# A change to a kernel

A Trainium2 kernel in raw Bass. Each change is traced through the code before it is run; then its result is given, and at the end why.

## The inputs

From the reference program:

~~~python
kernel_name = 'mk_adaln_ffn_d2_seqx_r4_fc2c5a'
~~~

The reference program's inputs, by name, type and shape:

~~~text
x: float32 [128, 64, 256]
cond_1024: float32 [128, 256]
L0_cond_W: float32 [256, 512]
L0_cond_b: float32 [256]
L0_cond_alpha: float32 [256]
L0_ffn_clip_x: float32 [1]
L0_ffn_clip_down: float32 [1]
L0_ffn_w_gate: float32 [704, 256]
L0_ffn_w_up: float32 [704, 256]
L0_ffn_w_down: float32 [256, 704]
L1_cond_w_q: float32 [256, 256]
L1_cond_b_q: float32 [256]
L1_cond_w_k: float32 [256, 256]
L1_cond_b_k: float32 [256]
L1_cond_w_v: float32 [256, 256]
L1_cond_b_v: float32 [256]
L1_cond_w_o: float32 [256, 256]
L1_cond_b_o: float32 [256]
L1_cond_w_f1: float32 [256, 1024]
L1_cond_b_f1: float32 [1024]
L1_cond_w_f2: float32 [1024, 256]
L1_cond_b_f2: float32 [256]
L1_cond_w_ada: float32 [256, 1536]
L1_cond_b_ada: float32 [1536]
L1_ffn_weight: float32 [256, 256]
L1_ffn_bias: float32 [256]
~~~

## The kernel

This version passes the check below. Parts that the changes do not touch are left out, as marked.

~~~python
import math
from contextlib import ExitStack
import numpy as np
import concourse.bass as bass
from concourse import mybir
F32 = mybir.dt.float32
BF16 = mybir.dt.bfloat16
I32 = mybir.dt.int32
I8 = mybir.dt.int8
F8 = mybir.dt.float8e4
ALU = mybir.AluOpType
ACT = mybir.ActivationFunctionType
AX = mybir.AxisListType
P = 128
B, T, D = 128, 64, 256
C = D // P
ROWS = B * T
INNER = 704
IC = -(-INNER // P)
# ... lines 20 to 23 left out
NG = 16
GR = ROWS // NG
GT = GR // P
GB = GR // T
BLK = 32
NBLK = D // BLK
EPAIRS = GB // 2
# ... lines 31 to 41 left out
TO_HEADS = _beta(HD / 2, 0.5) / _beta(D / 2, 0.5)
FROM_HEADS = 1.0 / TO_HEADS
# ... lines 44 to 474 left out
def hidden(nc, dr, k):
    ctx = ExitStack()
    with ctx:
# ... lines 478 to 600 left out
        def _(act):
# ... lines 602 to 611 left out
            for g in range(NG):
                for j in range(IC):
# ... lines 614 to 618 left out
                    if j in BY_POOL:
                        if g >= 1:
                            act.wait_ge(pool_hid, (g - 1) * len(BY_POOL) + BY_POOL.index(j) + 1)
                        nc.scalar.activation(up[:, BY_POOL.index(j), :], pu[n % NB][:, :], ACT.Copy,
                                             scale=k["wxscale"][:, IC + j:IC + j + 1]).then_inc(up_ready, 1)
# ... lines 624 to 778 left out
                    sp.dma_start(steps(k["x_dram"], order[n - 1]), xout[:, (n - 1) % 3, :, :]).then_inc(x_stored[(n - 1) % 3], 16)
            sp.wait_ge(xout_ready, 2 * NG)
            sp.dma_start(steps(k["x_dram"], order[NG - 1]), xout[:, (NG - 1) % 3, :, :]).then_inc(x_stored[(NG - 1) % 3], 16)
# ... lines 782 to 937 left out
class NormScales:
# ... lines 939 to 993 left out
    def vector_norm(self, dve):
        nc, k, t = self.nc, self.k, self.v
        mean, scale, shift = k["mv"][:, self.cols, 0], k["ln"][:, self.cols, 0], k["ln"][:, self.cols, 1]
# ... lines 997 to 1001 left out
def row_group(ap, g):
    return ap.rearrange("b t d -> (b t) d")[bass.ds(g * GR, GR), :].rearrange("(j p) d -> p j d", p=P)
# ... lines 1004 to 1022 left out
class MlpTiles:
# ... lines 1024 to 1026 left out
        self.scb, self.shb, self.gb = tiles["scb"], tiles["shb"], tiles["gb"]
        self.ut, self.y2, self.x2 = tiles["ut"], tiles["y2"], tiles["x2"]
        self.q0, self.xd, self.xdt = tiles["q0"], tiles["xd"], tiles["xdt"]
        self.xin, self.res = tiles["xin"], tiles["res"]
        self.first, self.parts, self.ones, self.eps2 = tiles["first"], tiles["parts"], tiles["ones"], tiles["eps2"]
        self.bmax, self.brec, self.junk, self.sc = tiles["bmax"], tiles["brec"], tiles["junk"], tiles["sc"]
        self.fT, self.fW, self.fM = tiles["fT"], tiles["fW"], tiles["fM"]
        self.S = {n: t[:, :] for n, t in self.sc.items()}
    def x1_row(self, g, j):
        return self.k["x1"][:, g * GT + j, :]
MLP_SMALL = ("un2", "lu", "ru", "su", "quad", "q2", "lq", "rq", "s1", "yn2", "ly", "ry", "sy", "sy2", "an2", "am2", "xa",
# ... lines 1038 to 1044 left out
class MlpOnPool:
    def __init__(self, nc, pool, k, z, s, t):
        self.nc, self.pool, self.k, self.z, self.s, self.t = nc, pool, k, z, s, t
    def clip_u(self, g):
# ... lines 1049 to 1059 left out
    def scaled_norms(self, g):
        pool, S, s = self.pool, self.z.S, self.s
        pool.wait_ge(s["sy_ready"], g + 1)
        pool.tensor_tensor(S["sy2"], S["sy"], S["sy"], ALU.mult).then_inc(s["pool_sy"], 1)
        pool.wait_ge(s["pool_sy"], g + 1)
        pool.wait_ge(s["an_ready"], (g + 1) * GT)
        if g >= 1:
            pool.wait_ge(s["act_tail"], 8 * (g - 1) + 1)
        pool.tensor_tensor(S["am2"], S["sy2"], S["an2"], ALU.mult).then_inc(s["am_ready"], 1)
# ... lines 1069 to 1080 left out
    def gate_step(self, g):
        pool, S, s, sq = self.pool, self.z.S, self.s, self.k["sq"]
        ps = Small(self.nc, Chain(pool, s["pool_gate"], 8 * g))
        pool.wait_ge(s["pool_pre"], 4 * (g + 1))
        if g >= 1:
            pool.wait_ge(s["pool_top"], g)
            pool.wait_ge(s["mob_ready"], g)
        pool.wait_ge(s["act_tail"], 8 * g + 6)
        ps.tt(S["th"], S["om"], S["inv"], ALU.mult)
        ps.tt(S["den"], sq[:, g * GT:(g + 1) * GT, 0], S["th"], ALU.mult)
        ps.tt(S["den"], S["den"], S["xs"], ALU.add)
        ps.tt(S["den"], S["den"], S["th"], ALU.mult)
        ps.c.wait()
        pool.tensor_scalar(S["den"], S["den"], 1.0, EPS, ALU.add, ALU.max).then_inc(s["den_ready"], 1)
        ps.c.add(pool.tensor_tensor(S["top"], S["xs"], S["th"], ALU.add))
        ps.c.add(pool.tensor_tensor(S["k"], S["w"], S["th"], ALU.mult))
        ps.tt(S["top"], S["top"], S["th"], ALU.mult)
        ps.ts(S["top"], S["top"], 1.0, 1.0, ALU.mult, ALU.add)
        assert ps.c.n == 8
# ... lines 1100 to 1107 left out
        pool.tensor_tensor(S["A"], S["top"], S["iden"], ALU.mult).then_inc(s["pool_top"], 1)
# ... lines 1109 to 1119 left out
        pool.tensor_tensor(self.blocks(z.q0), self.blocks(z.x2), self.spread(z.brec), ALU.mult, saturate=False).then_inc(s["v_ready"], 1)
# ... lines 1121 to 1130 left out
class MlpOnTensor:
    def __init__(self, nc, pe, k, z, s, t):
        self.nc, self.pe, self.k, self.z, self.s, self.t = nc, pe, k, z, s, t
    def turn_u(self, g):
# ... lines 1135 to 1180 left out
class MlpOnScalar:
    def __init__(self, nc, act, k, z, s, t):
        self.nc, self.act, self.k, self.z, self.s, self.t = nc, act, k, z, s, t
    def norms_u(self, g):
# ... lines 1185 to 1219 left out
    def norms_a(self, g):
# ... lines 1221 to 1228 left out
    def tanh_parts(self, g):
# ... lines 1230 to 1241 left out
    def inverse(self, g):
# ... lines 1243 to 1250 left out
    def scaled_u(self, g):
# ... lines 1252 to 1255 left out
    def turned_u(self, g):
# ... lines 1257 to 1264 left out
    def scaled_a(self, g):
# ... lines 1266 to 1279 left out
class MlpOnVector:
# ... lines 1281 to 1298 left out
    def modulate(self, g):
# ... lines 1300 to 1318 left out
    def outer(self, g):
# ... lines 1320 to 1332 left out
        for j in range(GT):
            nc.vector.scalar_tensor_tensor(z.y2[:, j, :], z.fW[:, j, 0:D], z.sc["s1"][:, j:j + 1], k["b2"][:, :], ALU.mult, ALU.add).then_inc(s["y2_ready"], 1)
    def gated(self, g):
        nc, dve, z, s = self.nc, self.dve, self.z, self.s
        dve.wait_ge(s["y2_ready"], (g + 1) * GT)
        dve.wait_ge(s["gb_loaded"], (g + 1) * 32)
        if g >= 2:
            dve.wait_ge(s["x2_ready"], (g - 1) * GT)
        nc.vector.tensor_tensor(z.a[g % 2], z.y2, z.gb, ALU.mult).then_inc(s["a_ready"], 1)
    def gate_sums(self, g):
        nc, dve, z, s = self.nc, self.dve, self.z, self.s
        dve.wait_ge(s["a_ready"], g + 1)
        for j in range(GT):
# ... lines 1346 to 1349 left out
            nc.vector.tensor_tensor_reduce(out=z.junk[3], in0=z.a[g % 2][:, j, :], in1=z.x1_row(g, j), scale=2.0, scalar=0.0,
                                           op0=ALU.mult, op1=ALU.add, accum_out=z.sc["xa"][:, j:j + 1]).then_inc(s["xa_ready"], 1)
    def moved(self, g):
        nc, dve, z, s = self.nc, self.dve, self.z, self.s
        if g >= 1:
            dve.wait_ge(s["v_ready"], g)
        elif self.t:
            dve.wait_ge(self.t["qbd_loaded"], NG * 64)
        dve.wait_ge(s["pool_top"], g + 1)
        for j in range(GT):
            dve.wait_ge(s["ab_ready"], g * GT + j + 1)
            nc.vector.scalar_tensor_tensor(z.x2[:, j, :], z.x1_row(g, j), z.sc["A"][:, j:j + 1], z.a[g % 2][:, j, :], ALU.mult, ALU.add).then_inc(s["x2_ready"], 1)
# ... lines 1362 to 1374 left out
    def result(self, g):
        nc, dve, z, s = self.nc, self.dve, self.z, self.s
        for h in range(2):
            dve.wait_ge(s["mx_ready"], 2 * g + h + 1)
            if h == 0:
# ... lines 1380 to 1382 left out
                elif self.t:
                    dve.wait_ge(self.t["score_ready"], NG * EPAIRS)
            nc.vector.tensor_tensor(z.res[:, 2 * h:2 * h + 2, :], z.fM[:, h * 512:(h + 1) * 512].rearrange("p (j d) -> p j d", j=2),
                                    z.xin[:, 2 * h:2 * h + 2, :], ALU.add).then_inc(s["res_ready"], 1)
    def norm(self, g):
# ... lines 1388 to 1402 left out
    def shift(self, g):
# ... lines 1404 to 1408 left out
def attention_mlp(nc, dr, k, out):
    ctx = ExitStack()
    with ctx:
# ... lines 1412 to 1430 left out
        ot = m.sb("ot", [P, C, GB, T])
        yo = m.sb("yo", [P, GT, D])
        a = m.sb("a", [P, GT, D])
        gb = m.sb("gb", [P, GT, D])
        xb = m.sb("xb", [P, GT, D])
# ... lines 1436 to 1438 left out
        junk4 = m.sb("junk4", [P, D], BF16)
# ... lines 1440 to 1446 left out
        sc = {n: m.sb("s_" + n, [P, GT]) for n in ("un2", "lu", "ru", "su", "yn2", "ly", "ry", "sy", "sy2", "an2", "am2", "xa", "la", "rn", "n", "e", "l1", "inv", "ld", "iden",
# ... lines 1448 to 1450 left out
        fB = m.ps("fB", [P, 1024])
# ... lines 1452 to 1479 left out
        z = MlpTiles(k, u=(u[:, :, :], xf[:, :, :]), a=(rows4(flat_y, GT * D), rows4(flat_y, 2 * GT * D)), scb=scb[:, :, :], shb=shb[:, :, :],
                     gb=rows4(flat_ysq, 0), ut=ut[:, :, :], y2=rows4(flat_y, 0), x2=rows4(flat_qt, 0), q0=flat_qk[:, 0:GT * D // 4].bitcast(F8).rearrange("p (j d) -> p j d", d=D),
# ... lines 1482 to 1486 left out
                     sc={n: m.sb("z_" + n, [P, GT]) for n in MLP_SMALL}, fT=fA, fW=bank, fM=fB)
# ... lines 1488 to 1494 left out
        def once(stage, g):
            if 0 <= g < NG and (stage.__func__, g) not in issued:
                issued.add((stage.__func__, g))
                stage(g)
# ... lines 1499 to 1504 left out
        def x1_row(g, j):
            return k["x1"][:, g * GT + j, :]
# ... lines 1507 to 1509 left out
        def _(sp):
            def load(g):
                sp.dma_start(xf[:, :, :], row_group(k["x_dram"], g)).then_inc(s["xf_loaded"], 16)
# ... lines 1513 to 1525 left out
            def second_rows(dst, part, g, loaded):
                for h in range(2):
                    sp.dma_start(dst[h * T:(h + 1) * T, :, :], gate_rows(k["g_dram"][ADA_ROWS.index(part)], g, h)).then_inc(zs[loaded], 16)
            def second_scale(g):
                sp.wait_ge(*((zs["um_ready"], g) if g else (s["um_ready"], NG)))
                second_rows(z.scb, 4, g, "sc_loaded")
            def second_shift(g):
                sp.wait_ge(*((zs["u_ready"], g) if g else (s["u_ready"], NG)))
                second_rows(z.shb, 3, g, "sh_loaded")
            def second_gate(g):
                sp.wait_ge(zs["a_ready"], g)
                second_rows(z.gb, 5, g, "gb_loaded")
            def stored_rows(g):
                sp.wait_ge(zs["res_ready"], (g + 1) * C)
                sp.dma_start(row_group(out, g), z.res).then_inc(zs["stored"], 16)
                if g + 1 < NG:
                    sp.dma_start(z.xin, row_group(k["x_dram"], g + 1)).then_inc(zs["xin_loaded"], 16)
            following(1)
            for i in range(NG + 1):
                head, front, mid, tail = stages(i)
# ... lines 1546 to 1560 stand in the diff
                    sp.wait_ge(s["qts_ready"], (i + 1) * C)
                    if i == 0:
                        sp.wait_ge(s["zero_ready"], 1)
# ... lines 1564 to 1574 stand in the diff
                    second_gate(i - 1)
                if 2 <= i + 1 < NG:
                    second_scale(i + 1)
                if 2 <= i + 1 < NG:
                    second_shift(i + 1)
# ... lines 1580 to 1583 left out
        def _(pool):
# ... lines 1585 to 1593 left out
            pool.memset(sc["e"][:, 0:1], 0.0).then_inc(s["const_ready"], 1)
            second = MlpOnPool(nc, pool, k, z, zs, s)
            def norm(n):
# ... lines 1597 to 1601 left out
            def shift(g):
# ... lines 1603 to 1605 left out
            def clip_u(g):
                pool.wait_ge(s["act_u"], 2 * (g + 1))
                if g >= 1:
                    pool.wait_ge(s["y_ready"], g * GT)
                pool.tensor_scalar(S["su"], S["ru"], CLIP, 1.0, ALU.mult, ALU.min).then_inc(s["su_ready"], 1)
            def scaled_y(i):
                pool.wait_ge(s["act_y"], 2 * i)
                if i >= 2:
                    pool.wait_ge(s["mob_ready"], i - 1)
                pool.tensor_scalar(S["sy"], S["ry"], CLIP, 1.0, ALU.mult, ALU.min).then_inc(s["sy_ready"], 1)
            def scaled_norms(g):
                ps = Small(nc, Chain(pool, s["pool_tail"], g * 13))
                pool.wait_ge(s["sy_ready"], g + 1)
                ps.tt(S["sy2"], S["sy"], S["sy"], ALU.mult)
                pool.wait_ge(s["an_ready"], (g + 1) * GT)
                if g >= 1:
                    pool.wait_ge(s["act_tail"], 8 * g - 2)
                ps.tt(S["am2"], S["sy2"], S["an2"], ALU.mult, s["am_ready"])
            def gate_step(i):
                g = i - 2
                ps = Small(nc, Chain(pool, s["pool_tail"], g * 13 + 1))
                pool.wait_ge(s["act_tail"], 8 * g + 6)
                pool.wait_ge(s["xa_ready"], (g + 1) * GT)
                ps.ts(S["num"], S["e"], -1.0, 1.0, ALU.mult, ALU.add)
                ps.tt(S["th"], S["num"], S["inv"], ALU.mult)
                ps.tt(S["k"], S["th"], S["rn"], ALU.mult)
                ps.tt(S["th"], S["th"], S["th"], ALU.mult)
                ps.tt(S["k"], S["k"], S["sy"], ALU.mult)
                ps.tt(S["num"], S["k"], S["xa"], ALU.mult)
                ps.ts(S["num"], S["num"], 2.0, 1.0, ALU.mult, ALU.add)
                ps.tt(S["den"], k["sq"][:, g * GT:(g + 1) * GT, 0], S["th"], ALU.mult)
                ps.tt(S["den"], S["den"], S["num"], ALU.add)
                ps.c.wait()
                pool.tensor_scalar(S["den"], S["den"], EPS, 0.0, ALU.max, ALU.add).then_inc(s["den_ready"], 1)
                ps.tt(S["num"], S["num"], S["th"], ALU.add)
                ps.tt(S["k"], S["k"], k["sq"][:, g * GT:(g + 1) * GT, 1], ALU.mult)
                ps.c.wait()
                pool.wait_ge(s["act_tail"], 8 * g + 8)
                ps.tt(S["A"], S["num"], S["iden"], ALU.mult)
                ps.tt(S["B"], S["k"], S["iden"], ALU.mult, s["mob_ready"])
                assert ps.c.n == 12
            for t in (vbd[:, :, :, :, :], qbd[:, :, :, :]):
                start.do(pool.memset(t, 0.0))
            start.do(pool.memset(headsum[:, :], 0.0))
            start.do(pool.memset(headsum[0:T, 0:HD], 1.0))
# ... lines 1651 to 1657 stand in the diff
                if tail:
                    scaled_y(i - 1)
                    scaled_norms(i - 2)
                if head:
                    shift(i + 1)
                if tail:
                    gate_step(i)
                if front:
                    pool.wait_ge(s["fac_ready"], i + 1)
                    if i >= 1:
                        pool.wait_ge(s["qkt_ready"], i * 2 * C)
                    for j in range(GT // 2):
# ... lines 1670 to 1683 stand in the diff
                once(second.clip_u, i)
                once(second.prepared, i - 2)
# ... lines 1686 to 1692 stand in the diff
        @block.tensor
        def _(pe):
            second = MlpOnTensor(nc, pe, k, z, zs, s)
            def turn_x(g):
                pe.wait_ge(s["u_ready"], g + 1)
                if g >= 1:
                    pe.wait_ge(s["y_ready"], g * GT - 1)
# ... lines 1700 to 1703 left out
            def turn(i):
                head, front, mid, tail = stages(i)
                def scores(n):
                    if n == 0:
                        pe.wait_ge(s["qbd_loaded"], i * (4 * 16))
                        pe.wait_ge(s["kpar_ready"], i * (2 * C))
                    else:
                        pe.wait_ge(s["exp_ready"], (i - 1) * EPAIRS + n)
                    for e in (2 * n, 2 * n + 1):
                        for c in range(C):
                            for r in range(2):
                                rows, at = slice(r * T, (r + 1) * T), (e % 2 * C + c) * 2 * T
                                last = nc.tensor.matmul(bk[r][:, at:at + 2 * T], kpar[rows, c, e, :, :].rearrange("p a t -> p (a t)"),
                                                        qbd[rows, c, 2 * r:2 * r + 2, e * T:(e + 1) * T], start=True, stop=True)
                    last.then_inc(s["score_ready"], 1)
                def values(n):
                    if n == 0:
                        pe.wait_ge(s["vbd_ready"], i * 4)
                    if n >= 2:
                        pe.wait_ge(s["o_ready"], (i - 1) * EPAIRS + n - 1)
                    pe.wait_ge(s["exp_ready"], (i - 1) * EPAIRS + n + 1)
                    for h in range(2):
                        for c in range(C):
                            for q in range(4):
                                x = h * C + c
                                nc.tensor.matmul(bk[2 + n % 2][VW * q:VW * (q + 1), x * T:(x + 1) * T], vbd[:, n, h, 4 * c + q, :],
                                                 pt_pairs[n % 2][:, q // 2, x, q % 2, :], start=True, stop=True)
                    for q in range(4):
                        last = nc.tensor.matmul(bk[2 + n % 2][VW * q:VW * (q + 1), VALS:2 * VALS], headsum[:, :],
                                                pt_pairs[n % 2][:, q // 2, :, q % 2, :], start=True, stop=True)
                    last.then_inc(s["pv_ready"], 1)
                def products(j):
                    if j == 0:
                        pe.wait_ge(s["ut_ready"], (i + 1) * C)
                    if j == 1 and i >= 2:
                        pe.wait_ge(s["yo_ready"], (i - 1) * C)
                    if j >= 2:
                        pe.wait_ge(s["y_ready"], i * GT + (j - 1))
                    dst = (fA, fB)[j % 2]
                    for w0, w1 in ((0, 512), (512, QKV)):
                        for c in range(C):
# ... lines 1745 to 1750 stand in the diff
                    scores(0)
                if front:
                    products(1)
                if mid:
                    values(0)
                if front:
                    products(2)
                if mid:
                    scores(1)
                if front:
                    products(3)
                def turn_qk(half):
                    for j in range(GT):
# ... lines 1764 to 1766 left out
                            pe.wait_ge(s["qk_dve"], i * (GT // 2) + j - GT // 2 + 1)
                        for b in (2 * half, 2 * half + 1):
# ... lines 1769 to 1789 stand in the diff
                    values(2)
                    out_product(0)
                    out_product(1)
                    values(3)
                if front:
                    if mid:
                        pe.wait_ge(s["exp_ready"], i * EPAIRS)
                    turn_qk(0)
                if mid:
                    out_product(2)
                if front:
                    if mid:
                        pe.wait_ge(s["o_ready"], i * EPAIRS)
# ... lines 1803 to 1815 left out
        def _(act):
# ... lines 1817 to 1822 left out
            def squares_u(g):
                act.wait_ge(s["u_ready"], g + 1)
                for j in range(GT):
                    if g >= 1 or j:
                        act.wait_ge(s["un_ready"], g * GT + j)
                    nc.scalar.activation(junk1[:, :], u[:, j, :], ACT.Square, accum_out=sc["un2"][:, j:j + 1]).then_inc(s["un_ready"], 1)
            def turned_u(g):
# ... lines 1830 to 1834 left out
            def norms_u(g):
# ... lines 1836 to 1841 left out
            def turn(i):
                head, front, mid, tail = stages(i)
                def squares_yo(i):
                    for j in range(GT):
                        act.wait_ge(s["yo_ready"], (i - 1) * C + (j // 2 + 1))
                        if i >= 2 or j:
                            act.wait_ge(s["yn_ready"], (i - 1) * GT + j)
                        nc.scalar.activation(junk2[:, :], yo[:, j, :], ACT.Square, accum_out=sc["yn2"][:, j:j + 1]).then_inc(s["yn_ready"], 1)
                    cy = Chain(act, s["act_y"], 2 * (i - 1))
                    act.wait_ge(s["yn_ready"], i * GT)
                    if i >= 2:
                        act.wait_ge(s["sy_ready"], i - 1)
                    cy.do(nc.scalar.activation(S["ly"], S["yn2"], ACT.Ln, bias=eps2[:, 0:1]))
                    cy.add(nc.scalar.activation(S["ry"], S["ly"], ACT.Exp, scale=-0.5))
                def square_y(j):
                    act.wait_ge(s["y_ready"], i * GT + (j + 1))
                    if i >= 1 or j >= 2:
                        act.wait_ge(s["hs_ready"], i * GT + (j - 1))
                    nc.scalar.activation(ysq[:, j % 2, :], y[:, j, :], ACT.Square).then_inc(s["ysq_ready"], 1)
                def exponentials(n):
                    act.wait_ge(s["score_ready"], (i - 1) * EPAIRS + (n + 1))
                    if n >= 2:
                        act.wait_ge(s["pv_ready"], (i - 1) * EPAIRS + (n - 1))
                    nc.scalar.activation(pt[n % 2], bank[:, 0:2, :].rearrange("p r n -> p (r n)"), ACT.Exp, scale=1.0 / math.sqrt(HD)).then_inc(s["exp_ready"], 1)
                def inverse_sums(n):
                    act.wait_ge(s["pv_ready"], (i - 1) * EPAIRS + (n + 1))
                    nc.scalar.activation(rden[:, n, :], bk[2 + n % 2][:, VALS:2 * VALS], ACT.Ln).then_inc(s["dln_ready"], 1)
                    act.wait_ge(s["dln_ready"], (i - 1) * EPAIRS + (n + 1))
                    nc.scalar.activation(rden[:, n, :], rden[:, n, :], ACT.Exp, scale=-1.0).then_inc(s["rden_ready"], 1)
                g = i - 2
                c = Chain(act, s["act_tail"], 8 * g)
                def norms_a():
                    for j in range(GT):
                        if j == 0:
                            act.wait_ge(s["a_ready"], g + 1)
# ... lines 1877 to 1880 left out
                        nc.scalar.activation(junk3[:, :], a[:, j, :], ACT.Square, accum_out=sc["an2"][:, j:j + 1]).then_inc(s["an_ready"], 1)
                def tanh_parts():
# ... lines 1883 to 1887 left out
                    c.do(nc.scalar.activation(S["n"], S["la"], ACT.Exp, scale=0.5))
                    c.do(nc.scalar.activation(S["e"], S["n"], ACT.Exp, scale=-2.0))
                    c.do(nc.scalar.activation(S["l1"], S["e"], ACT.Ln, bias=ones[:, 0:1]))
                    c.add(nc.scalar.activation(S["inv"], S["l1"], ACT.Exp, scale=-1.0))
                def inverse():
                    act.wait_ge(s["den_ready"], g + 1)
                    c.do(nc.scalar.activation(S["ld"], S["den"], ACT.Ln))
                    c.add(nc.scalar.activation(S["iden"], S["ld"], ACT.Exp, scale=-1.0))
                def scaled_a():
                    act.wait_ge(s["mob_ready"], g + 1)
                    for j in range(GT):
# ... lines 1899 to 1904 stand in the diff
                    squares_yo(i - 1)
                if front:
                    square_y(0)
                if tail:
                    norms_a()
                if front:
                    square_y(1)
                if mid:
                    inverse_sums(0)
                if tail:
                    tanh_parts()
                if mid:
                    exponentials(1)
                if front:
                    square_y(2)
                if mid:
                    exponentials(2)
                if front:
                    square_y(3)
                if i == NG - 1:
                    scales_a.scalar_norms(act)
                if tail:
# ... lines 1927 to 1941 stand in the diff
                if i == NG - 1:
                    scales_a.scalar_log(act)
                if tail:
                    scaled_a()
                if mid:
                    inverse_sums(3)
                if i == NG - 1:
                    scales_a.scalar_root(act)
                if front:
                    for c_ in range(C):
                        act.wait_ge(s["qkt_ready"], i * (2 * C) + (c_ + 1))
                        if i >= 1 and c_ == 0:
                            act.wait_ge(s["qbd_loaded"], i * (4 * 16))
# ... lines 1955 to 1962 stand in the diff
                        for par in range(2):
                            nc.scalar.activation(kpar[:, c_, :, par, :], by_batch(bk[C + c_][:, :]), ACT.Copy,
                                                 scale=k["mask"][:, par:par + 1]).then_inc(s["kpar_ready"], 1)
# ... lines 1966 to 1979 stand in the diff
                if i == 8:
                    scales_b.scalar_log(act)
                if i == 10:
# ... lines 1983 to 1999 stand in the diff
                once(second.tanh_parts, i - 2)
        @block.vector
        def _(dve):
# ... lines 2003 to 2008 left out
            def modulate(g):
# ... lines 2010 to 2012 left out
            def turn(i):
                head, front, mid, tail = stages(i)
                def gated():
# ... lines 2016 to 2021 stand in the diff
                    dve.wait_ge(s["a_ready"], i - 1)
# ... lines 2023 to 2029 stand in the diff
                    if j == 0:
                        dve.wait_ge(s["su_ready"], i + 1)
                        if mid:
                            dve.wait_ge(s["vbd_ready"], i * 4)
                    dve.wait_ge(s["qkv_ready"], i * GT + (j + 1))
                    nc.vector.scalar_tensor_tensor(y[:, j, :], dst[:, 0:QKV], sc["su"][:, j:j + 1], k["bqkv"][:, :], ALU.mult, ALU.add).then_inc(s["y_ready"], 1)
                def head_norms(j):
                    dve.wait_ge(s["ysq_ready"], i * GT + (j + 1))
                    nc.vector.tensor_reduce(out=hsum[:, j * 3 * HEADS:(j + 1) * 3 * HEADS], in_=ysq[:, j % 2, :].rearrange("p (h d) -> p h d", d=HD),
                                            axis=AX.X, op=ALU.add).then_inc(s["hs_ready"], 1)
                def outputs(n):
                    dve.wait_ge(s["rden_ready"], (i - 1) * EPAIRS + (n + 1))
                    nc.vector.tensor_tensor(ot[:, :, 2 * n:2 * n + 2, :].rearrange("p c e t -> p e c t"),
# ... lines 2043 to 2051 stand in the diff
                        if i >= 3:
                            dve.wait_ge(s["mv_ready"], (i - 2) * GT)
                        nc.vector.bn_stats(stats[:, j, :], x1_row(i - 2, j)).then_inc(s["bst_ready"], 1)
# ... lines 2055 to 2070 stand in the diff
                    modulate(i + 1)
                if front:
                    head_norms(0)
                if mid:
                    outputs(0)
                if i == NG - 1:
                    scales_a.vector_squares(dve)
                if front:
                    product(2)
                    head_norms(1)
                if front:
# ... lines 2082 to 2084 left out
                    dve.wait_ge(s["hs_ready"], (i + 1) * GT)
# ... lines 2086 to 2090 left out
                if front:
# ... lines 2092 to 2094 left out
                    nc.vector.scalar_tensor_tensor(fac[:, :, :], rnh[:, 0:NH].rearrange("p (v h) -> p v h", h=HEADS), CLIP,
                                                   sb[:, :].unsqueeze(2).broadcast_to([P, 3 * GT, HEADS]), ALU.mult, ALU.min).then_inc(s["fac_ready"], 1)
                if front:
# ... lines 2098 to 2100 left out
                    for j in range(GT // 2, GT):
                        nc.vector.tensor_tensor(qk[:, j, :].rearrange("p (h d) -> p h d", d=HD), y[:, j, 0:2 * D].rearrange("p (h d) -> p h d", d=HD),
                                                fac[:, 3 * j:3 * j + 2, :].rearrange("p q h -> p (q h)").unsqueeze(2).broadcast_to([P, 2 * HEADS, HD]),
# ... lines 2104 to 2123 stand in the diff
                                dve.wait_ge(s["fac_ready"], i + 1)
                                if i == 0:
                                    dve.wait_ge(s["zero_ready"], 1)
                                if mid:
                                    dve.wait_ge(s["pv_ready"], i * EPAIRS)
                            nc.vector.tensor_tensor(vbd[w, :, h, :, a_ * HD:(a_ + 1) * HD],
                                                    y[r, :, 2 * D:].rearrange("p j (q a d) -> p j q a d", a=2, d=HD)[:, :, :, a_, :],
# ... lines 2131 to 2143 stand in the diff
                    scales_a.vector_norm(dve)
            dve.wait_ge(s["ln_x"], 1)
            dve.wait_ge(s["xf_loaded"], 16)
            for j in range(GT):
                nc.vector.tensor_scalar(u[:, j, :], xf[:, j, :], ln_of(0, j, 0), ln_of(0, j, 1), ALU.mult, ALU.add).then_inc(s["xhat_ready"], 1)
            modulate(0)
            dve.wait_ge(s["um_ready"], 1)
# ... lines 2151 to 2159 stand in the diff
                if i == 7:
                    scales_b.vector_quotient(dve)
                if i == 9:
# ... lines 2163 to 2170 stand in the diff
                once(second.maxima, i - 4)
                once(second.outer, i - 2)
# ... lines 2173 to 2181 stand in the diff
    ctx = ExitStack()
    with ctx:
# ... lines 2184 to 2186 left out
        k = {
            "ident": keep("ident", [P, P]),
            "bqkv": keep("bqkv", [P, 3 * D]), "bo": keep("bo", [P, D]), "b2": keep("b2", [P, D]), "bmx": keep("bmx", [P, D]),
            "bg": keep("bg", [P, 2 * D]),
            "bb": keep("bb", [P, 1]),
            "wqkv": keep("wqkv", [P, C, 3 * D]), "wo": keep("wo", [P, C, D]),
# ... lines 2193 to 2196 left out
            "g_dram": nc.dram_tensor("g_rows", (len(ADA_ROWS), B, D), F32, kind="Internal").ap(),
            "d_dram": nc.dram_tensor("d_scales", (D,), F32, kind="Internal").ap(),
            "hid_dram": nc.dram_tensor("hidden_rows", (len(SPILLED), P, IC, GR), F32, kind="Internal").ap(),
            "x_dram": nc.dram_tensor("x_rows", (B, T, D), F32, kind="Internal").ap(),
# ... lines 2201 to 2242 left out
~~~

## The check

Each version is built for the chip and then run in the instruction-level simulator with its race detector on. The run must end, and the outputs must be finite and agree with the reference within bounds. A version can fail by a data race, a semaphore race, a deadlock, NaN or inf, wrong values, a read of memory that it has not written, or a refusal by the build. The simulator fills memory that was never written with NaN and refuses most reads of bytes that still belong to an earlier tile. The race detector takes semaphore waits and drains, with what follows from them, as order. Queue order serves between TensorE's matmuls and transposes, except in the row-tile case below; on another engine it does not order a compute instruction's write after an earlier compute instruction's read, whatever the distance. It also counts as data races, when nothing orders them, two engines on one PSUM bank and 32-partition quadrant, reads included; two matmuls from different row tiles of one tiling mode into one bank and quadrant; and two Pool instructions in which different Q7 cores both read or both write the same 16 partitions, the cores being counted from each operand's start partition. A wait on an engine's compute instruction covers its earlier compute instructions. Most reads of SBUF or PSUM bytes last written under another tensor's name are refused, padding included.

## Change 1, to the kernel above

~~~diff
--- before.py
+++ after.py
@@ -1546,15 +1546,15 @@
                 if i == NG - 1:
                     second_scale(0)
                     second_shift(0)
+                if i == NG:
+                    second_scale(1)
+                    second_shift(1)
+                    sp.wait_ge(s["hs_ready"], NG * GT)
+                    second_rows(z.gb, 5, 0, "gb_loaded")
                 if mid:
                     if i >= 2:
                         sp.wait_ge(s["a_ready"], i - 1)
                     batch_rows(gb, 2, i - 1, "gb_loaded")
-                if i == NG:
-                    sp.wait_ge(s["hs_ready"], NG * GT)
-                    second_rows(z.gb, 5, 0, "gb_loaded")
-                    second_scale(1)
-                    second_shift(1)
                 if i < NG - 2:
                     following(i + 2)
                 if front:
@@ -1564,11 +1564,12 @@
                     for p in range(4):
                         r = slice(32 * p, 32 * p + 32)
                         sp.dma_start(qbd[r, :, p, :], qt[r, :, :]).then_inc(s["qbd_loaded"], 16)
-                if mid:
+                if mid and i < NG:
                     if i >= 2:
                         sp.wait_ge(s["x1_ready"], (i - 1) * GT)
                     sp.dma_start(xb[:, :, :], row_group(k["x_dram"], i - 1)).then_inc(s["xb_loaded"], 16)
             sp.wait_ge(s["score_ready"], NG * EPAIRS)
+            sp.dma_start(z.res, row_group(k["x_dram"], NG - 1)).then_inc(s["xb_loaded"], 16)
             sp.dma_start(z.xin, row_group(k["x_dram"], 0)).then_inc(zs["xin_loaded"], 16)
             for i in range(NG + 5):
                 if 1 <= i - 1 < NG:
@@ -1651,7 +1652,7 @@
             pool.memset(headsum[T:2 * T, HD:2 * HD], 1.0).then_inc(s["zero_ready"], 1)
             pool.wait_ge(s["zero_ready"], 1)
             clip_u(0)
-            for i in range(NG + 1):
+            for i in range(NG):
                 head, front, mid, tail = stages(i)
                 if head:
                     norm(i + 1)
@@ -1670,14 +1671,14 @@
                         pool.tensor_tensor(qk[:, j, :].rearrange("p (h d) -> p h d", d=HD), y[:, j, 0:2 * D].rearrange("p (h d) -> p h d", d=HD),
                                            fac[:, 3 * j:3 * j + 2, :].rearrange("p q h -> p (q h)").unsqueeze(2).broadcast_to([P, 2 * HEADS, HD]),
                                            ALU.mult).then_inc(s["qk_ready"], 1)
-                if i == NG:
-                    once(second.clip_u, 0)
                 if head:
                     clip_u(i + 1)
-                if i == NG:
-                    scaled_y(i)
-                if i == NG:
-                    once(second.clip_u, 1)
+            once(second.clip_u, 0)
+            scaled_y(NG - 1)
+            once(second.clip_u, 1)
+            scaled_norms(NG - 2)
+            gate_step(NG)
+            scaled_y(NG)
             for i in range(NG + 4):
                 once(second.scaled_norms, i - 2)
                 once(second.products, i - 4)
@@ -1686,7 +1687,7 @@
                 once(second.gate_step, i - 2)
                 once(second.quotients, i - 3)
                 once(second.factors, i - 2)
-                if i == 1:
+                if i == 2:
                     scaled_norms(NG - 1)
                     gate_step(NG + 1)
                 once(second.clip_y, i - 1)
@@ -1745,6 +1746,30 @@
                             last = nc.tensor.matmul(dst[:, w0:w1], ut[:, c, j * P:(j + 1) * P], k["wqkv"][:, c, w0:w1],
                                                     start=(c == 0), stop=(c == C - 1))
                     last.then_inc(s["qkv_ready"], 1)
+                def out_product(j):
+                    if front and j == 0:
+                        pe.wait_ge(s["y_ready"], (i + 1) * GT)
+                    pe.wait_ge(s["o_ready"], (i - 1) * EPAIRS + j + 1)
+                    for c in range(C):
+                        last = nc.tensor.matmul(fB[:, j * D:(j + 1) * D], ot[:, c, 2 * j:2 * j + 2, :].rearrange("p e t -> p (e t)"), k["wo"][:, c, :],
+                                                start=(c == 0), stop=(c == C - 1))
+                    if j % 2:
+                        last.then_inc(s["yop_ready"], 1)
+                if i == NG:
+                    scores(0)
+                    scores(1)
+                    values(0)
+                    scores(2)
+                    values(1)
+                    scores(3)
+                    values(2)
+                    out_product(0)
+                    out_product(1)
+                    values(3)
+                    out_product(2)
+                    once(second.turn_u, 0)
+                    out_product(3)
+                    return
                 if front:
                     products(0)
                 if mid:
@@ -1769,21 +1794,10 @@
                             last = nc.tensor.transpose(bk[b][:, j * P:(j + 1) * P], qk[:, j, b * P:(b + 1) * P], k["ident"][:, :])
                             if j == GT - 1:
                                 last.then_inc(s["qkt_ready"], 1)
-                def out_product(j):
-                    if front and j == 0:
-                        pe.wait_ge(s["y_ready"], (i + 1) * GT)
-                    pe.wait_ge(s["o_ready"], (i - 1) * EPAIRS + j + 1)
-                    for c in range(C):
-                        last = nc.tensor.matmul(fB[:, j * D:(j + 1) * D], ot[:, c, 2 * j:2 * j + 2, :].rearrange("p e t -> p (e t)"), k["wo"][:, c, :],
-                                                start=(c == 0), stop=(c == C - 1))
-                    if j % 2:
-                        last.then_inc(s["yop_ready"], 1)
                 if mid:
                     scores(2)
                     values(1)
                     scores(3)
-                if i == NG:
-                    once(second.turn_u, 0)
                 if head:
                     turn_x(i + 1)
                 if mid:
@@ -1899,6 +1913,20 @@
                         nc.scalar.activation(x1_row(g, j), a[:, j, :], ACT.Copy, scale=sc["B"][:, j:j + 1]).then_inc(s["ab_ready"], 1)
                 if i == NG + 1:
                     return {"norms_a": norms_a, "tanh_parts": tanh_parts, "inverse": inverse, "scaled_a": scaled_a}
+                if i == NG:
+                    exponentials(0)
+                    exponentials(1)
+                    inverse_sums(0)
+                    exponentials(2)
+                    inverse_sums(1)
+                    exponentials(3)
+                    once(second.norms_u, 0)
+                    inverse_sums(2)
+                    once(second.scaled_u, 0)
+                    inverse_sums(3)
+                    once(second.turned_u, 0)
+                    squares_yo(NG - 1)
+                    return {"norms_a": norms_a, "tanh_parts": tanh_parts, "inverse": inverse, "scaled_a": scaled_a, "squares_yo": squares_yo}
                 if mid:
                     exponentials(0)
                 if i >= 2:
@@ -1927,15 +1955,11 @@
                     inverse()
                 if mid:
                     inverse_sums(1)
-                if i == NG:
-                    once(second.norms_u, 0)
                 if front:
                     act.wait_ge(s["tot_ready"], i + 1)
                     nc.scalar.activation(rnh[:, :], hsum[:, :], ACT.Ln, bias=eps2[:, 0:1]).then_inc(s["lnh_ready"], 1)
                     act.wait_ge(s["lnh_ready"], i + 1)
                     nc.scalar.activation(rnh[:, :], rnh[:, :], ACT.Exp, scale=-0.5).then_inc(s["rn_ready"], 1)
-                if i == NG:
-                    once(second.scaled_u, 0)
                 if mid:
                     exponentials(3)
                     inverse_sums(2)
@@ -1955,8 +1979,6 @@
                         nc.scalar.activation(qt[:, c_, :], bk[c_][:, :], ACT.Copy).then_inc(s["qts_ready"], 1)
                 if head:
                     turned_u(i + 1)
-                if i == NG:
-                    once(second.turned_u, 0)
                 if front:
                     for c_ in range(C):
                         act.wait_ge(s["qkt_ready"], i * (2 * C) + (C + c_ + 1))
@@ -1966,14 +1988,12 @@
                 if head:
                     squares_u(i + 1)
                     norms_u(i + 1)
-                if i == NG:
-                    squares_yo(i)
             turned_u(0)
             squares_u(0)
             norms_u(0)
-            for i in range(NG + 1):
+            for i in range(NG):
                 turn(i)
-            last_gate = turn(NG + 1)
+            gates = {2: turn(NG), 3: turn(NG + 1)}
             for i in range(NG + 5):
                 if i == 6:
                     scales_b.scalar_norms(act)
@@ -1983,17 +2003,23 @@
                     scales_b.scalar_root(act)
                 once(second.scaled_u, i - 1)
                 once(second.turned_xd, i - 5)
-                if i == 2:
-                    last_gate["norms_a"]()
-                    last_gate["tanh_parts"]()
+                if i in gates:
+                    gates[i]["norms_a"]()
+                if i == 3:
+                    gates[i]["tanh_parts"]()
                 once(second.root_quad, i - 2)
                 once(second.inverse, i - 3)
                 once(second.turned_u, i - 1)
                 if i == 2:
-                    last_gate["inverse"]()
+                    gates[i]["tanh_parts"]()
+                    gates[i]["squares_yo"](NG)
+                if i == 3:
+                    gates[i]["inverse"]()
                 once(second.norms_y, i - 2)
                 if i == 2:
-                    last_gate["scaled_a"]()
+                    gates[i]["inverse"]()
+                if i in gates:
+                    gates[i]["scaled_a"]()
                 once(second.norms_a, i - 2)
                 once(second.scaled_a, i - 3)
                 once(second.norms_u, i)
@@ -2016,6 +2042,7 @@
                     dve.wait_ge(s["yo_ready"], (i - 1) * C)
                     dve.wait_ge(s["gb_loaded"], (i - 1) * 32)
                     dve.wait_ge(s["xb_loaded"], (i - 1) * 16)
+                    held = z.res if i == NG + 1 else xb[:, :, :]
                     if i >= 3:
                         dve.wait_ge(s["ab_ready"], (i - 2) * GT)
                     nc.vector.tensor_tensor(a[:, :, :], yo[:, :, :], gb[:, :, :], ALU.mult).then_inc(s["a_ready"], 1)
@@ -2023,7 +2050,7 @@
                     for j in range(GT):
                         if i >= 3 or j:
                             dve.wait_ge(s["xa_ready"], (i - 2) * GT + j)
-                        nc.vector.tensor_tensor_reduce(out=junk4[:, :], in0=a[:, j, :], in1=xb[:, j, :], scale=1.0, scalar=0.0,
+                        nc.vector.tensor_tensor_reduce(out=junk4[:, :], in0=a[:, j, :], in1=held[:, j, :], scale=1.0, scalar=0.0,
                                                        op0=ALU.mult, op1=ALU.add, accum_out=sc["xa"][:, j:j + 1]).then_inc(s["xa_ready"], 1)
                 def product(j):
                     dst = (fA, fB)[j % 2]
@@ -2043,9 +2070,10 @@
                                             bk[2 + n % 2][:, 0:VALS].rearrange("p (e c t) -> p e c t", c=C, t=T),
                                             rden[:, n, :].rearrange("p (e c t) -> p e c t", c=C, t=T), ALU.mult).then_inc(s["o_ready"], 1)
                 def moved():
+                    held = z.res if i == NG + 1 else xb[:, :, :]
                     for j in range(GT):
                         dve.wait_ge(s["ab_ready"], (i - 2) * GT + (j + 1))
-                        nc.vector.scalar_tensor_tensor(x1_row(i - 2, j), xb[:, j, :], sc["A"][:, j:j + 1], x1_row(i - 2, j), ALU.mult, ALU.add).then_inc(s["x1_ready"], 1)
+                        nc.vector.scalar_tensor_tensor(x1_row(i - 2, j), held[:, j, :], sc["A"][:, j:j + 1], x1_row(i - 2, j), ALU.mult, ALU.add).then_inc(s["x1_ready"], 1)
                 def moments():
                     for j in range(GT):
                         dve.wait_ge(s["x1_ready"], (i - 2) * GT + (j + 1))
@@ -2055,16 +2083,34 @@
                     for j in range(GT):
                         dve.wait_ge(s["bst_ready"], (i - 2) * GT + (j + 1))
                         nc.vector.bn_aggr(k["mv"][:, (i - 2) * GT + j, :], stats[:, j, :]).then_inc(s["mv_ready"], 1)
+                def output_sums():
+                    for c in range(C):
+                        dve.wait_ge(s["yop_ready"], (i - 1) * C + (c + 1))
+                        if i >= 2 and c == 0:
+                            dve.wait_ge(s["a_ready"], i - 1)
+                            dve.wait_ge(s["yn_ready"], (i - 1) * GT)
+                        nc.vector.scalar_tensor_tensor(yo[:, 2 * c:2 * c + 2, :], fB[:, c * 512:(c + 1) * 512].rearrange("p (j d) -> p j d", j=2), FROM_HEADS,
+                                                       k["bo"][:, :].unsqueeze(1).broadcast_to([P, 2, D]), ALU.mult, ALU.add).then_inc(s["yo_ready"], 1)
                 if i == NG + 1:
                     return {"gated": gated, "moved": moved, "moments": moments}
+                if i == NG:
+                    once(second.norm, 0)
+                    once(second.modulate, 0)
+                    once(second.shift, 0)
+                    outputs(0)
+                    once(second.norm, 1)
+                    outputs(1)
+                    gated()
+                    once(second.modulate, 1)
+                    outputs(2)
+                    once(second.shift, 1)
+                    outputs(3)
+                    output_sums()
+                    return {"moved": moved, "moments": moments}
                 if front:
                     product(0)
                 if tail:
                     gated()
-                if i == NG:
-                    once(second.norm, 0)
-                    once(second.modulate, 0)
-                    once(second.shift, 0)
                 if front:
                     product(1)
                 if head:
@@ -2104,20 +2150,14 @@
                                                 ALU.mult).then_inc(s["qk_dve"], 1)
                 if mid:
                     outputs(2)
-                if not front and mid:
-                    outputs(3)
-                if tail:
-                    moved()
                 if i == NG - 1:
                     scales_a.vector_scale(dve)
-                if i == NG:
-                    once(second.norm, 1)
-                    once(second.modulate, 1)
-                    once(second.shift, 1)
                 if front:
                     for a_ in range(2):
                         if a_ == 1 and mid:
                             outputs(3)
+                        if a_ == 1 and tail:
+                            moved()
                         for h in range(2):
                             r, w = slice(h * T, (h + 1) * T), slice(a_ * T, (a_ + 1) * T)
                             if a_ == 0 and h == 0:
@@ -2131,13 +2171,7 @@
                                                     fac[r, :, :].rearrange("p (j v) (q a) -> p j v q a", v=3, a=2)[:, :, 2, :, a_].unsqueeze(3).broadcast_to([T, GT, PAIRS, HD]),
                                                     ALU.mult).then_inc(s["vbd_ready"], 1)
                 if mid:
-                    for c in range(C):
-                        dve.wait_ge(s["yop_ready"], (i - 1) * C + (c + 1))
-                        if i >= 2 and c == 0:
-                            dve.wait_ge(s["a_ready"], i - 1)
-                            dve.wait_ge(s["yn_ready"], (i - 1) * GT)
-                        nc.vector.scalar_tensor_tensor(yo[:, 2 * c:2 * c + 2, :], fB[:, c * 512:(c + 1) * 512].rearrange("p (j d) -> p j d", j=2), FROM_HEADS,
-                                                       k["bo"][:, :].unsqueeze(1).broadcast_to([P, 2, D]), ALU.mult, ALU.add).then_inc(s["yo_ready"], 1)
+                    output_sums()
                 if tail:
                     moments()
                 if i == NG - 1:
@@ -2151,9 +2185,9 @@
             dve.wait_ge(s["sh_loaded"], 32)
             nc.vector.tensor_tensor(u[:, :, :], u[:, :, :], shb[:, :, :], ALU.add).then_inc(s["u_ready"], 1)
             second.split_bias(flat_o[0:1, 0:3 * D], flat_ot[0:1, 0:3 * D // 2].bitcast(BF16))
-            for i in range(NG + 1):
+            for i in range(NG):
                 turn(i)
-            last_gate = turn(NG + 1)
+            gates = {2: turn(NG), 3: turn(NG + 1)}
             for i in range(NG + 5):
                 if i == 5:
                     scales_b.vector_squares(dve)
@@ -2163,8 +2197,8 @@
                     scales_b.vector_scale(dve)
                 if i == 11:
                     scales_b.vector_norm(dve)
-                if i == 2:
-                    last_gate["gated"]()
+                if i == 3:
+                    gates[i]["gated"]()
                 once(second.quads, i - 2)
                 once(second.moved, i - 4)
                 once(second.norm, i)
@@ -2173,9 +2207,9 @@
                 once(second.gated, i - 2)
                 once(second.modulate, i)
                 once(second.shift, i)
-                if i == 2:
-                    last_gate["moved"]()
-                    last_gate["moments"]()
+                if i in gates:
+                    gates[i]["moved"]()
+                    gates[i]["moments"]()
                 once(second.gate_sums, i - 2)
                 once(second.result, i - 5)
 def build(nc, dr, out):
~~~

### Trace

1. The hunks in order.
- SP: `second_scale(1)`, `second_shift(1)` and the `z.gb` rows move ahead of `batch_rows(gb, ...)` at i = NG. The last x block goes to `z.res` instead of `xb`, on `xb_loaded`.
- Pool: the first loop shrinks to `range(NG)`. A tail follows it: `clip_u(0)`, `scaled_y(15)`, `clip_u(1)`, `scaled_norms(14)`, `gate_step(16)`, `scaled_y(16)`. The block for group 15 moves from i == 1 to i == 2.
- PE: a straight order for turn NG. `out_product` is defined earlier.
- ACT: a straight order for turn NG. The gate of group 14 runs at i = 2 of the second loop and that of group 15 at i = 3.
- DVE: `held` selects `z.res` or `xb`. `output_sums` becomes a function. Turn NG is a straight list. `moved` goes between `a_` passes. The gates run at i = 2 and 3.

2. Constants: NG = 16, C = 2, GT = 4, EPAIRS = 4. Group g of the first layer ends in turn g + 2.

3. SP: can the 16th `xb_loaded` DMA help to meet the wait for 240 in `gated` of turn 16? The 16th is issued after `sp.wait_ge(s["score_ready"], 64)`, which does not involve DVE. Earlier on SP, at i = 16, stands `sp.wait_ge(s["a_ready"], i - 1)`, that is 15. `gated` of turn 16 raises `a_ready` to 15 and has itself passed `xb_loaded` ≥ 240. The two loads are therefore ordered by a completion. `z.res` is written after score 64, the same condition that `result` states for it. Closed.

4. SP order: `second_scale(1)` waits for `um_ready` 1 and `second_shift(1)` for `u_ready` 1. DVE issues `modulate(0)` and `shift(0)` before `gated` in turn 16. The wait for `a_ready` 15 comes later on SP, so no cycle forms.

5. PE turn 16: `scores(1)` needs `exp_ready` 61, `values(0)` 61, `scores(2)` 62, `scores(3)` 63, `values(2)` needs `o_ready` 61, and `values(3)` needs 62 and `exp_ready` 64. ACT issues exponentials 0, 1, then `inverse_sums(0)` (`pv_ready` 61), exponentials 2 (`pv_ready` 61), `inverse_sums(1)` (62), and exponentials 3 (62). Each is fed by an earlier PE instruction. `out_product(0)` overwrites `fB` after `o_ready` 61, which follows DVE's earlier reads of `fB`. This turn drains.

6. Turn 16 on DVE: `gated` needs `yo_ready` 30, `gb_loaded` 480, `xb_loaded` 240 and `ab_ready` 56. The last comes from `scaled_a` for group 13 in turn 15 (14 × 4 = 56). `output_sums` waits for `a_ready` 15 and `yn_ready` 60. `squares_yo(15)` on ACT raises the latter and needs `yo_ready` 29 and 30, already given. Good.

7. Pool tail: `scaled_y(15)` waits for `act_y` 30 and `mob_ready` 14, both given. `scaled_norms(14)` waits for `an_ready` 60, from ACT `gates[2]["norms_a"]`. ACT reaches it after `scaled_u(1)`, whose `clip_u(1)` Pool has already issued. `gate_step(16)` waits for `act_tail` 118 and 120. ACT gives them with `tanh_parts` and `inverse`, the latter after `norms_y(0)`. `squares_yo(16)` needs `sy_ready` 15, which `scaled_y(15)` gave. Whether `norms_y(0)` needs more of Pool is in left-out lines; nothing printed says so.

8. Second loop, i = 2 on Pool: `scaled_norms(0)`, `clip_u(2)`, `prepared(0)`, `gate_step(0)`, `factors(0)`, and only then `scaled_norms(15)` and `gate_step(17)`. Before the change this block ran at i = 1, ahead of every `second.gate_step`. ACT at i = 3: `scaled_u(2)`, `norms_a` and `tanh_parts` of group 15, `root_quad(1)`, `second.inverse(0)`, then the group 15 `inverse`. Question: does Pool need `second.inverse(0)` before it reaches `scaled_norms(15)`?

9. The product `pool.tensor_tensor(S["A"], S["top"], S["iden"], ALU.mult).then_inc(s["pool_top"], 1)` reads `iden`. By the pattern of the first layer's `inverse`, ACT writes that as Exp of −Ln(den); for group 0 this is `once(second.inverse, i - 3)`, at i = 3. Which method holds the product is left out, but a printed wait bounds it. `second.gate_step(g)` for g ≥ 1 starts with `pool.wait_ge(s["pool_top"], g)`. At i = 3 `gate_step(1)` is issued before `quotients(0)`, so the increment to 1 cannot be in `quotients(0)`, or the passing version would stop on itself. It cannot be in `products(0)` either, first issued at i = 4. It must come from `gate_step(0)` or `factors(0)`, both at i = 2 and both ahead of `scaled_norms(15)`.

10. Pool at i = 2 therefore stands at the `A` product of group 0 until `iden` of group 0 is written. The wait is in the left-out lines 1100 to 1107, but the value has no other source, and the passing version had to order it. Pool's queue is in order, so `scaled_norms(15)` stays behind it.

11. The ACT side: `gates[3]["tanh_parts"]` turns `la` into `n`, `e`, `l1` and `inv`. Its first lines are left out. `la` is the log of the gate norm, and `scaled_norms(15)` produces that norm as `am2` with `s["am_ready"]`; nothing else consumes `am2`. So ACT waits there for `am_ready` 16, which is Pool's blocked instruction. `second.inverse(0)` stands after it in ACT's in-order stream.

12. Does another path break the ring? For a group from 0 to NG - 1 `once` skips only what was issued already, and no earlier `second.inverse(0)` is printed on ACT. DVE is no help: `gates[3]["gated"]` lets `norms_a` proceed, but `am2` comes from Pool alone. The ring is Pool `A` of group 0 → ACT `second.inverse(0)` → ACT `tanh_parts` of group 15 → Pool `scaled_norms(15)` → Pool `A` of group 0. In the earlier order `scaled_norms(15)` and `gate_step(17)` came before `gate_step(0)`, and ACT served group 15 at i = 2, ahead of `second.inverse(0)`, so no ring existed.

13. Other places, briefly: `moved` between the `a_` passes waits for `ab_ready` from ACT's `scaled_a`, before the `kpar` copies; those wait for PE transposes, not for the second `vbd` half. `held` is `z.res` only for turn 17, after `xb_loaded` 256.

14. Weighing: the SP and turn 16 reorderings close on their counts. The ring of step 12 depends on no timing and would stop Pool and ACT on every schedule. No race found in the printed lines comes ahead of it. The remaining doubt is in the left-out waits of `factors` and `tanh_parts`, whose data needs are fixed by printed reads. The forecast is a hang.

Verdict before the run: it deadlocks (chance of passing: 8 in 100).

### Result

The version deadlocked.

~~~text
DeadlockException: Deadlock detected!
simulate(): machine quiescent with 43 timeline(s) still parked — deadlock:
  core 0 I-11326: parked on SemWait { wait: SyncWait { sync_type: semaphore, id: 102, ant_name: Some("t_z_y2_ready"), wait_mode: sem_ge_imm, wait_value: Some(5), wait_reg: None }, receive_overhead_ns: 29 }
  core 0 I-14062: parked on SemWait { wait: SyncWait { sync_type: semaphore, id: 252, ant_name: Some("t_am_ready"), wait_mode: sem_ge_imm, wait_value: Some(16), wait_reg: None }, receive_overhead_ns: 4 }
  core 0 I-16970: parked on SemWait { wait: SyncWait { sync_type: semaphore, id: 104, ant_name: Some("t_z_act_q"), wait_mode: sem_ge_imm, wait_value: Some(4), wait_reg: None }, receive_overhead_ns: 11 }
[cut]
~~~

## Trying a fix

Step 12 of the trace names this ring. `t_am_ready` at 16 is ACT's group 15 `tanh_parts`; `t_z_act_q` at 4 and `t_z_y2_ready` at 5 likely belong to group 1, queued behind it. The message is cut. Only Pool's `scaled_norms(NG - 1)` must move ahead.

~~~diff
--- before.py
+++ after.py
@@ -1685,9 +1685,10 @@
                 once(second.clip_u, i)
                 once(second.prepared, i - 2)
+                if i == 2:
+                    scaled_norms(NG - 1)
                 once(second.gate_step, i - 2)
                 once(second.quotients, i - 3)
                 once(second.factors, i - 2)
                 if i == 2:
-                    scaled_norms(NG - 1)
                     gate_step(NG + 1)
                 once(second.clip_y, i - 1)
~~~

Pool gives `am_ready` 16 before group 0's gate, so ACT passes `tanh_parts` and reaches `second.inverse(0)`. `gate_step(NG + 1)` stays behind `factors(0)`, because its `act_tail` 128 comes from the ACT `inverse` that follows `second.inverse(0)`; moving both would close another ring. The `pool_tail` counts 195 and 196 keep their order. Left-out waits, or a race over `z.res` or other shared bytes that the deadlock hid, remain the risk, yet passing is more likely. Chance of passing: 77 in 100.

The patched version passed the check.

The run confirms the split: `scaled_norms(NG - 1)` frees ACT, while `gate_step(NG + 1)` stays behind `factors`. It cures the ring and keeps both halves of the block at i == 2. In exchange Pool's `second.gate_step(0)` now stands behind the wait for `an_ready` 64, which ACT gives with group 15's `norms_a` at its i = 3. The patched version was not run on a chip. "Only Pool's `scaled_norms(NG - 1)` must move ahead" is too narrow: by the printed order ACT could instead issue group 15's `tanh_parts` after `second.inverse(0)`. `y2_ready` rises by GT = 4 per group in the printed loop, so 5 belongs to group 1; which group `t_z_act_q` at 4 serves was guessed at left-out lines.

## Why change 1 failed

An in-order queue must not wait for a result whose producer stands behind an instruction that needs a later entry of that same queue. This comes from the code's waits, of which Pool's wait for `iden` is inferred at left-out lines, and the Trainium skill's PSUM page states strict FIFO queues for ScalarE and GpSimdE. The passing kernel had both halves of Pool's block at i == 1 and served group 15 on ACT ahead of `second.inverse(0)`. A chip's queues would wait on the same semaphores and hang too; not run.

The trace in hindsight. The forecast was right, and steps 8 to 12 decided it. Recounted, 15 × 16 = 240, 15 × 32 = 480, 14 × 4 = 56, `act_tail` 118 and 120, and exp counts 61 to 64 hold. Step 3 is wrong that `score_ready` 64 does not involve DVE: PE's `scores(3)` stands behind `values(0)`, which waits for `vbd_ready` 64 from DVE's turn 15. Its conclusion rests on `a_ready` 15 and stands. Step 10 placed a wait in left-out lines, and step 11 took the opening of `tanh_parts` from its data needs; the message confirms the second, while the first stays unseen. Step 7 left open whether `norms_y(0)` needs more of Pool. The patched version, with that call still ahead of the gate's `inverse` at i = 2, settles that it does not block. The trace named no second fault, and the run showed none.

To carry over. When a block on one in-order queue is moved a trip later, list what now stands ahead of it there, and check that the engine waiting for its result issues every input of those instructions before that wait.
